# A change to a kernel

A Trainium2 kernel in raw Bass. Each change is traced through the code before it is run; then its result is given, and at the end why.

## The kernel

This version passes the check below. Parts that the changes do not touch are left out, as marked.

~~~python
from contextlib import ExitStack, contextmanager
import concourse.bass as bass
from concourse import mybir
F32 = mybir.dt.float32
I32 = mybir.dt.int32
BF16 = mybir.dt.bfloat16
ALU = mybir.AluOpType
ACT = mybir.ActivationFunctionType
AX_X = mybir.AxisListType.X
P = 128
CH = 7
GT = 14
OH = 8
WIN = 448
LN_EPS = 1e-05
BN_EPS = 1e-05
class Chain:
    def __init__(self, eng, sem):
        self.eng, self.sem, self.n, self.steps = eng, sem, 0, 0
    def __call__(self, ins):
        ins.then_inc(self.sem, 1)
# ... lines 22 to 25 left out
        base, before = self.n, self.steps
# ... lines 27 to 31 left out
def gnn_ffn(nc, x, src, dst, edge_weight, g_W1, g_b1, g_W2, g_b2, g_gamma, g_beta,
            gate_w, gate_b, e_W1, e_b1, e_W2, e_b2, out):
    N, D = x.shape
    E = src.shape[0]
    NX, _, H = e_W1.shape
    KC = D // P
    HC = H // P
    NT = -(-N // P)
    TAIL = N - (NT - 1) * P
    NP = NT * P
    NCH = NT // CH
    ET = -(-E // (P * 2 * GT)) * 2 * GT
    NG = ET // GT
    RB = -(-(ET + 2 * GT) // P)
    EC = RB * P
# ... lines 47 to 50 left out
    FT = (2 * N + NX * (P - 1)) // P
# ... lines 52 to 54 left out
    total = nc.dram_tensor("total_rows", (NP + P, D), F32, kind="Internal").ap()
    with ExitStack() as ctx:
        def sb(name, cols, dt=F32):
            return ctx.enter_context(nc.sbuf_tensor(name, [P, cols], dt))
        def sem(name):
            return ctx.enter_context(nc.semaphore(name))
        X = sb("X", NT * D)
        ACC = sb("ACC", KC * NP)
        arena = sb("arena", NX * (KC * H + HC * D))
        acc = ACC[:, :].rearrange("p (c n) -> p c n", c=KC)
# ... lines 65 to 69 left out
        G = arena[:, 0:at]
        S = arena[:, at:at + 2 * GT * P]
# ... lines 72 to 74 left out
        LO = arena[:, at:at + 2 * OH * P]
        at += 2 * OH * P
        HI = arena[:, at:at + 2 * OH * NT]
# ... lines 78 to 95 left out
        tile_i = early(NG).bitcast(I32)
        tile_f = early(2 * NG)
        assert at <= KC * NP
# ... lines 99 to 106 left out
        T8 = NT * NX
        XN = late(2 * CH * DX)
        prob, sel1, sel2, sA, sB = [late(T8) for _ in range(5)]
        pos, texp_f, texp_i = late(2 * NT), late(FT), late(FT, I32)
        choice = late(4 * NT)
        tile_b = late(2 * NT, BF16)
        pos_i = prob[:, 0:2 * NT].bitcast(I32)
        pos_lo, pos_hi = [prob[:, n * NT:(n + 1) * NT].bitcast(BF16) for n in (2, 3)]
        slot_i = prob[:, 4 * NT:4 * NT + FT].bitcast(I32)
        ffn_at = at
        hot_lo = [late(CH * P, BF16) for _ in range(2)]
        hot_hi = [late(3 * CH * FT, BF16) for _ in range(2)]
        end = at
        at = ffn_at
        xs = late(4 * DX)
# ... lines 122 to 129 stand in the diff
        gstg = sb("gstg", 2, I32)
        iota = sb("iota", WIN)
        offs = sb("offs", NW)
        dcol = sb("dcol", NW)
        ident, before, ones, not_pad = [sb(n, P) for n in ("ident", "before", "ones", "not_pad")]
        zeros = sb("zeros", D)
        turns = sb("turns", 4)
        tmp = sb("tmp", 2 * D)
        rank8, place, spare = sb("rank8", NX), sb("place", 1), sb("spare", 1)
        iota7 = tmp[:, 0:CH * P // 2].bitcast(BF16)
        tile_at = sb("tile_at", FT)
        W1g, W2g = sb("W1g", KC * D), sb("W2g", KC * D)
        gw = sb("gw", KC * NX)
        b1g, b2g, gam, bet = [sb(n, D) for n in ("b1g", "b2g", "gam", "bet")]
        gb = sb("gb", NX)
# ... lines 145 to 150 stand in the diff
        b1rows, sd_b = ln, mean_b
        red, cw1, cw2 = sb("red", NT), sb("cw1", NT), sb("cw2", NT)
        valid = sb("valid", NT)
        nmean, ssq = valid, red
        cap, capx, endx = sb("cap", NX), sb("capx", NX), sb("endx", NX)
        cap_i = sb("cap_i", NX, I32)
        pstg = sb("pstg", 8, I32)
        wab, wcol = sb("wab", 4), sb("wcol", 4)
        dscr = sb("dscr", 1)
        psum = ctx.enter_context(nc.psum_tensor("psum", [P, 8, 512], F32))
        def bank(b, cols, n=1):
            return psum[:, b:b + n, :].rearrange("p b f -> p (b f)")[:, 0:cols]
        ld_edges, ld_const, ld_exp = sem("ld_edges"), sem("ld_const"), sem("ld_exp")
        ld_x = [sem(f"ld_x{n}") for n in range(NCH)]
# ... lines 165 to 179 left out
        gathered = [sem(f"gathered{n}") for n in range(2 * GT)]
        s_ready, summed, added, agg_done = sem("s_ready"), sem("summed"), sem("added"), sem("agg_done")
        gen_staged, gen_turn, gen_gathered = sem("gen_staged"), sem("gen_turn"), sem("gen_gathered")
        sem_gen_chain, fast_chain = sem("gen_chain"), sem("fast_chain")
        ffn_turn, ffn_turn2 = sem("ffn_turn"), sem("ffn_turn2")
# ... lines 185 to 190 stand in the diff
        lmax_set, exp_done = sem("lmax_set"), sem("exp_done")
        member_set, rank_done, pos_set = sem("member_set"), sem("rank_done"), sem("pos_set")
        xn_ready, choice_set, choice_in = sem("xn_ready"), sem("choice_set"), sem("choice_in")
        xn_stored = [sem(f"xn_stored{n}") for n in range(2)]
        total_set, iota7_set = sem("total_set"), sem("iota7_set")
# ... lines 196 to 205 left out
        Q = NT
        SLOT_CH = [(NCH + 1) // 2, NCH // 2]
        FFN_TURNS = (FT - 6) // 4
        Y_DVE = 4
        def four_by_four(eng, step):
            for j in range(4):
                step(j, j)
            with eng.Fori(1, FFN_TURNS) as i:
                for u in range(4):
# ... lines 215 to 220 stand in the diff
            return table[bass.ds(c * (CH * P), tiles * P), :].rearrange("(t p) d -> p t d", p=P)
        def tile3(ap, n=CH):
            return ap.rearrange("p (t d) -> p t d", t=n)
        with nc.Block() as block:
            @block.sync
            def _(sp):
                for a, r in ((src, src_row), (dst, dst_row), (edge_weight, w_row)):
                    sp.dma_start(r[:, 0:EFULL * P].rearrange("p (b e) -> p b e", b=EFULL),
                                 a[0:EFULL * P * P].rearrange("(b p e) -> p b e", p=P, e=P)).then_inc(ld_edges, 16)
                sp.wait_ge(r_pad, 3)
                for a, r in ((src, src_row), (dst, dst_row), (edge_weight, w_row)):
                    e0 = EFULL * P * P
                    sp.dma_start(r[0:EROWS, EFULL * P:EC],
                                 a[e0:e0 + EROWS * P].rearrange("(p e) -> p e", e=P)).then_inc(ld_edges, 16)
                    sp.dma_start(r[EROWS:EROWS + 1, EFULL * P:EFULL * P + EREST],
                                 a[e0 + EROWS * P:E].rearrange("(p e) -> p e", p=1)).then_inc(ld_edges, 16)
                for c in range(NCH):
                    if c < NCH - 1:
                        sp.dma_start(tile3(X[:, c * CH * D:(c + 1) * CH * D]), rows_of(x, c)).then_inc(ld_x[c], 16)
                    else:
                        sp.wait_ge(x_pad, 1)
                        t0 = (NT - 1) * D
                        sp.dma_start(tile3(X[:, c * CH * D:t0], CH - 1), rows_of(x, c, CH - 1)).then_inc(ld_x[c], 16)
                        sp.dma_start(X[0:TAIL, t0:t0 + D], x[(NT - 1) * P:N, :]).then_inc(ld_x[c], 16)
                sp.wait_ge(zeros_set, 1)
                sp.dma_start(rows_x[NP:NP + P, 0:D], zeros[:, :]).then_inc(spare_zeroed, 16)
                sp.dma_start(rows_x[NP:NP + P, D:DX], zeros[:, 0:DX - D]).then_inc(spare_zeroed, 16)
                sp.dma_start(total[NP:NP + P, :], zeros[:, :]).then_inc(spare_zeroed, 16)
                def self_loads(layer):
                    for n in range(2):
                        sp.wait_ge(y_stored[n], 16 * SLOT_CH[n] * (layer + 1))
                    if layer:
                        sp.wait_ge(self_turned, 1 + Q * layer)
                    sp.dma_start(self_rows[:, 0:D], y_tab[layer][(NT - 1) * P:NP, :]).then_inc(self_in[0], 16)
                    with sp.Fori(0, (NT - 1) // 2) as i:
                        for h in range(2):
                            u = (h + 1) % 2
                            sp.wait_ge(self_turned, i * 2 + (Q * layer + h + 1))
                            sp.dma_start(self_rows[:, u * D:(u + 1) * D],
                                         y_tab[layer][bass.ds(i * (2 * P) + h * P, P), :]).then_inc(self_in[u], 16)
                for c in range(NCH):
                    sp.wait_ge(y0_dve, Y_DVE * (c + 1))
                    sp.wait_ge(y0_act, (CH - Y_DVE) * (c + 1))
                    sp.dma_start(rows_of(y_tab[0], c), tile3(Y0[:, c * CH * D:(c + 1) * CH * D])).then_inc(y_stored[c % 2], 16)
                self_loads(0)
                for c in range(NCH):
                    sp.wait_ge(y_ready, 1 + CH * (c + 1))
                    r0 = (c % 2) * CH * D
                    sp.dma_start(rows_of(y_tab[1], c), tile3(YR[:, r0:r0 + CH * D])).then_inc(y_stored[c % 2], 16)
                self_loads(1)
                sp.wait_ge(agg_done, 2)
                for e in range(NX):
                    sp.dma_start(w1e[:, e * KC * H:(e + 1) * KC * H].rearrange("p (c h) -> p c h", c=KC),
                                 e_W1[e].rearrange("(c p) h -> p c h", p=P)).then_inc(ld_exp, 16)
# ... lines 275 to 281 stand in the diff
                    sp.wait_ge(choice_in, c + 1)
                    r0 = (c % 2) * CH * DX
                    sp.dma_start(rows_of(rows_x, c), tile3(XN[:, r0:r0 + CH * DX])).then_inc(xn_stored[c % 2], 16)
                sp.wait_ge(added_out, 16 * FT)
                wide = 30
                most = N // (16 * wide) * 16 * wide
                sp.dma_start(out[0:most, :].rearrange("(a b) d -> a (b d)", b=wide),
                             total[0:most, :].rearrange("(a b) d -> a (b d)", b=wide)).then_inc(copied_out, 16)
                sp.dma_start(out[most:N, :], total[most:N, :]).then_inc(copied_out, 16)
                sp.wait_ge(copied_out, 32)
            @block.gpsimd
            def _(pool):
# ... lines 294 to 297 left out
                g.iota(rank8[:, :], [[-1, NX]], base=NX, channel_multiplier=0, allow_small_or_imprecise_dtypes=True)
# ... lines 299 to 301 left out
                g.memset(ident[:, :], 0.0)
                g.memset(before[:, :], 0.0)
                g.memset(ones[:, :], 1.0)
# ... lines 305 to 313 left out
                def take_turn(sem_turn, n, at=0):
                    pool.wait_ge(sem_turn, n)
                    g.tensor_tensor(turns[:, at:at + 1], zeros[:, 0:1], zeros[:, 1:2], ALU.add).then_inc(sem_turn, 1)
                pool.sem_inc(turn, 1)
                pool.sem_inc(gen_turn, 1)
# ... lines 319 to 323 left out
                for layer in range(2):
                    if layer == 1:
                        for c in range(NCH):
                            pool.wait_ge(lin_done, CH * (c + 1))
                            g.memset(acc[:, :, c * CH * P:(c + 1) * CH * P], 0.0).then_inc(acc_zero, 1)
                    for n in range(2):
                        pool.wait_ge(y_stored[n], 16 * SLOT_CH[n] * (layer + 1))
                    with pool.If(general == 0):
                        with pool.Fori(0, NG // 2) as i:
# ... lines 333 to 340 left out
                    with pool.Else():
                        with pool.Fori(0, ET) as i:
                            pool.wait_ge(gen_staged, i + (ET * layer + 1))
                            take_turn(gen_turn, i + (ET * layer + 1))
# ... lines 345 to 355 stand in the diff
                       allow_small_or_imprecise_dtypes=True)
                g.iota(tile_b.rearrange("p (k t) -> p k t", k=2), [[0, 2], [1, NT]], base=0, channel_multiplier=0,
                       allow_small_or_imprecise_dtypes=True).then_inc(iota7_set, 1)
                pool.wait_ge(choice_set, 1)
                for c in range(NCH):
                    if c >= 2:
                        pool.wait_ge(xn_stored[c % 2], 16 * (c // 2))
                    g.tensor_copy(tile3(XN[:, (c % 2) * CH * DX:(c % 2 + 1) * CH * DX])[:, :, D:DX],
# ... lines 364 to 368 left out
                pool.wait_ge(total_set, 16 * NCH)
# ... lines 370 to 374 left out
                def scatter_add(n, u):
                    pool.wait_ge(a_staged, n + 1)
                    pool.wait_ge(ys_ready, n + 1)
                    if not isinstance(n, int) or n:
                        pool.wait_ge(added_out, n * 16)
                    take_turn(ffn_turn2, n + 1, 2)
                    pool.indirect_dma_start(total, bass.IndirectOffsetOnAxis(pstg[:, 4 + u:5 + u], 0),
                                            ys[:, u * D:(u + 1) * D], None, compute_op=ALU.add).then_inc(added_out, 16)
                pool.sem_inc(ffn_turn, 1)
                pool.sem_inc(ffn_turn2, 1)
# ... lines 385 to 392 left out
            def _(act):
# ... lines 394 to 406 left out
                for c in range(NCH):
                    act.wait_ge(ld_x[c], 32 if c == NCH - 1 else 16)
# ... lines 409 to 412 left out
                    for t in tiles:
                        chain(a.activation(tmp[:, 0:D], X[:, t * D:(t + 1) * D], ACT.Square, bias=nmean[:, t:t + 1],
                                           accum_out=ssq[:, t:t + 1]))
                a.activation(tmp[:, D:D + 1], tmp[:, 0:1], ACT.Identity).then_inc(moments_set, 1)
                act.wait_ge(deg_var, 1)
                a.activation(rstd[:, :], rstd[:, :], ACT.Sqrt).then_inc(deg_sd, 1)
# ... lines 419 to 421 left out
                for c in range(NCH):
                    for j in range(Y_DVE, CH):
                        t = CH * c + j
                        a.activation(Y0[:, t * D:(t + 1) * D], X[:, t * D:(t + 1) * D], ACT.Identity,
                                     bias=nb[:, t:t + 1], scale=sc[:, t:t + 1]).then_inc(y0_act, 1)
                act.sem_inc(y_ready, 1)
                for c in range(NCH):
                    for j in range(CH):
# ... lines 430 to 432 left out
                        act.wait_ge(lin_used, 1 + t + 1)
                        a.activation(YR[:, n * D:(n + 1) * D], tmp[:, (j % 2) * D:(j % 2 + 1) * D], ACT.Relu,
                                     scale=dinv[:, t:t + 1]).then_inc(y_ready, 1)
                with act.Fori(0, NCH) as c:
# ... lines 437 to 461 stand in the diff
                for c in range(NCH):
                    if c >= 2:
                        act.wait_ge(xn_stored[c % 2], 16 * (c // 2))
                    for j in range(CH):
                        n, t = (c % 2) * CH + j, CH * c + j
                        a.activation(XN[:, n * DX:n * DX + D], X[:, t * D:(t + 1) * D], ACT.Identity,
                                     bias=nmr[:, t:t + 1], scale=rstd[:, t:t + 1]).then_inc(xn_ready, 1)
                def gelu(j, slot):
                    e = act.value_load(texp_i[0:1, bass.ds(j, 1)], min_val=0, max_val=NX - 1)
                    act.wait_ge(h_done, j + 1)
                    if not isinstance(j, int) or j >= 1:
                        act.wait_ge(o_done, j)
                    for c in range(HC):
                        ins = a.activation(hT[:, slot * H + c * P:slot * H + (c + 1) * P],
                                           psum[:, 2 + slot, c * P:(c + 1) * P], ACT.Gelu,
                                           bias=b1e[:, bass.ds(e * HC + c, 1)])
                    ins.then_inc(h_act, 1)
                def ffn_step(j, u):
                    if not isinstance(j, int) or j + 1 < FT:
                        gelu(j + 1, (u + 1) % 2)
                    act.wait_ge(yb_ready, j + 1)
                    if not isinstance(j, int) or j >= 4:
                        act.wait_ge(added_out, (j - 3) * 16)
                    a.activation(ys[:, u * D:(u + 1) * D], yb[:, (u % 2) * D:(u % 2 + 1) * D], ACT.Copy,
                                 scale=wcol[:, u:u + 1]).then_inc(ys_ready, 1)
# ... lines 487 to 490 left out
            def _(dve):
# ... lines 492 to 494 left out
                v.memset(src_row[:, last0:EC], 0).then_inc(r_pad, 1)
                v.memset(dst_row[:, last0:EC], N - 1).then_inc(r_pad, 1)
                v.memset(w_row[:, last0:EC], 0.0).then_inc(r_pad, 1)
                v.memset(X[:, (NT - 1) * D:NT * D], 0.0).then_inc(x_pad, 1)
                v.memset(zeros[:, :], 0.0).then_inc(zeros_set, 1)
                dve.sem_inc(oh_free, 2)
                dve.sem_inc(self_added, 2)
# ... lines 502 to 509 stand in the diff
                dve.wait_ge(edges_turned, 1)
                v.tensor_copy(dstT[:, :], bank(0, EC, 2)).then_inc(dstT_set, 1)
                chain(v.tensor_copy(dint[:, :], bank(0, EC, 2)))
                dve.wait_ge(base_bc, 1)
                chain(v.tensor_scalar(base_f[:, :], bank(6, NG), float(NP - P), None, ALU.min))
                chain(v.tensor_copy(base_i[:, :], base_f[:, :]))
                chain(v.tensor_tensor(dst_rel[:, 0:ET].rearrange("p (g t) -> p g t", t=GT),
                                      dstT[:, 0:ET].rearrange("p (g t) -> p g t", t=GT),
                                      base_f[:, :].unsqueeze(2).broadcast_to([P, NG, GT]), ALU.subtract))
                v.tensor_reduce(bad[:, 0:1], dst_rel[:, 0:ET], AX_X, ALU.max)
                chain(v.tensor_reduce(bad[:, 1:2], dst_rel[:, 0:ET], AX_X, ALU.min))
                chain(v.tensor_scalar(bad[:, 2:3], bad[:, 0:1], float(P - 1), None, ALU.is_gt))
                v.tensor_scalar(bad[:, 3:4], bad[:, 1:2], 0.0, bad[:, 2:3], ALU.is_lt, ALU.add).then_inc(bad_set, 1)
# ... lines 523 to 525 left out
                v.tensor_scalar(dst_lo[:, :].bitcast(I32), dint[:, :], P - 1, None, ALU.bitwise_and)
                v.tensor_scalar(dst_hi[:, :].bitcast(I32), dint[:, :], P.bit_length() - 1, None, ALU.logical_shift_right)
# ... lines 528 to 530 left out
                v.tensor_copy(lo_b, dst_lo[:, :].bitcast(I32))
                chain(v.tensor_copy(dint[:, :].bitcast(F32), dst_hi[:, :].bitcast(I32)))
                v.tensor_scalar(tiles2[:, :, 1], tiles2[:, :, 0], 1.0, None, ALU.add)
# ... lines 534 to 552 left out
                with dve.If(general == 0):
# ... lines 554 to 564 left out
                    for h in range(2):
                        ins = v.tensor_copy(sums[:, 6 * (NG + h):6 * (NG + h + 1)], bank(2 + h, 6))
                    chain_fast(ins)
                    v.tensor_reduce(deg_cols, sums[:, 12:6 * (NG + 2)].rearrange("p (g k) -> p g k", k=3), AX_X,
                                    ALU.add).then_inc(deg_summed, 1)
# ... lines 570 to 574 left out
                with dve.Else():
                    gen_chain(v.tensor_copy(dst_lo[:, :], dst_lo[:, :].bitcast(I32)))
                    gen_chain(v.tensor_copy(dst_hi[:, :], dint[:, :].bitcast(F32)))
                    with dve.Fori(0, ET // (2 * OH)) as i:
                        for h in range(2):
                            dve.wait_ge(oh_free, i * 2 + (h + 1))
                            for j in range(OH):
# ... lines 582 to 585 left out
                                v.tensor_scalar(HI[:, n * NT:(n + 1) * NT], iota[:, 0:NT], dst_hi[:, bass.ds(t, 1)],
                                                wT[:, bass.ds(t, 1)], ALU.is_equal, ALU.mult).then_inc(hi_ready, 1)
# ... lines 588 to 596 left out
                v.tensor_scalar(rstd[:, :], ssq[:, :], 1.0 / D, LN_EPS, ALU.mult, ALU.add).then_inc(deg_var, 1)
# ... lines 598 to 608 left out
                v.tensor_tensor(nb[:, :], nmr[:, :], dinv[:, :], ALU.mult).then_inc(sc_set, 1)
                dve.wait_ge(sc_set, 1)
                for c in range(NCH):
                    for j in range(Y_DVE):
                        t = CH * c + j
                        v.tensor_scalar(Y0[:, t * D:(t + 1) * D], X[:, t * D:(t + 1) * D], sc[:, t:t + 1],
                                        nb[:, t:t + 1], ALU.mult, ALU.add).then_inc(y0_dve, 1)
                def add_self(layer, n, t, u):
                    dve.wait_ge(self_turned, n + (1 + Q * layer + 1))
                    a = acc[:, :, bass.ds(t * P, P)]
                    v.tensor_tensor(a, a, bank(4 + u, D).rearrange("p (c n) -> p c n", c=KC),
                                    ALU.add).then_inc(self_added, 1)
                def aggregate(layer):
                    dve.wait_ge(acc_zero, 1 + NCH * layer)
# ... lines 623 to 625 left out
                    with dve.If(general == 0):
                        for h in range(2):
                            v.tensor_copy(stg[:, h * GT:(h + 1) * GT], srcT[:, h * GT:(h + 1) * GT]).then_inc(staged, 1)
                        def group(i, h, own):
                            k = i * 2 + h
                            for j in range(GT):
                                n = h * GT + j
                                t = i * (2 * GT) + n
                                v.tensor_scalar(S[:, n * P:(n + 1) * P], iota[:, 0:P], dst_rel[:, bass.ds(t, 1)],
                                                wT[:, bass.ds(t, 1)], ALU.is_equal, ALU.mult).then_inc(s_ready, 1)
# ... lines 636 to 640 left out
                            v.tensor_copy(stg[:, h * GT:(h + 1) * GT],
                                          srcT[:, bass.ds(k * GT + 2 * GT, GT)]).then_inc(staged, 1)
                            if own:
                                dve.wait_ge(self_added, k + (Q * layer + 4))
                            a = acc[:, :, bass.ds(b, P)]
                            v.tensor_tensor(a, a, psum[:, 2 * h:2 * h + 2, 0:P], ALU.add).then_inc(added, 1)
                        dve.wait_ge(self_added, Q * layer + 3)
# ... lines 648 to 654 left out
                    with dve.Else():
                        with dve.Fori(0, OWN) as i:
                            for h in range(2):
                                add_self(layer, i * 2 + (h + 1), i * 2 + h, (h + 1) % 2)
                        dve.wait_ge(self_added, 2 + Q * (layer + 1))
                        with gen_chain.loop(ET, 1) as i:
                            v.tensor_copy(gstg[:, 0:1], srcT[:, bass.ds(i, 1)]).then_inc(gen_staged, 1)
                            gen_chain(v.tensor_scalar(dcol[:, :], offs[:, :], dstT[:, bass.ds(i, 1)], None, ALU.add))
                            for w in range(NW):
                                v.tensor_scalar(S[:, 0:WIN], iota[:, :], dcol[:, w:w + 1], wT[:, bass.ds(i, 1)],
                                                ALU.is_equal, ALU.mult).then_inc(gen_s, 1)
                                dve.wait_ge(gen_summed, i * NW + (ET * NW * layer + w + 1))
                                dve.wait_ge(gen_added, i * NW + (ET * NW * layer + w + 1))
                                a = acc[:, :, w * WIN:(w + 1) * WIN]
                                v.tensor_tensor(a, a, psum[:, 0:2, 0:WIN], ALU.add).then_inc(gen_added, 1)
# ... lines 670 to 672 left out
                with dve.Fori(0, NCH) as c:
                    for j in range(CH):
                        q = c * CH + j
                        dve.wait_ge(lin_done, q + 1)
                        dve.wait_ge(y_ready, prior(q, j))
                        v.scalar_tensor_tensor(out=tmp[:, (j % 2) * D:(j % 2 + 1) * D], in0=bank(6 + j % 2, D),
# ... lines 679 to 684 stand in the diff
                        dve.wait_ge(lin_done, q + (Q + 1))
                        v.scalar_tensor_tensor(out=acc[:, :, bass.ds(q * P, P)],
                                               in0=bank(6 + j % 2, D).rearrange("p (c n) -> p c n", c=KC),
                                               scalar=dinv[:, bass.ds(q, 1)],
# ... lines 689 to 717 stand in the diff
                    chain(v.tensor_copy(dscr[:, :], zeros[:, 0:1]))
                    chain(v.tensor_copy(mv[:, bass.ds(c * 2 * CH, 2 * CH)], mv7[:, :]))
                v.tensor_scalar(rstd[:, :], var, LN_EPS, None, ALU.add).then_inc(ln2_var, 1)
                dve.wait_ge(ln2_sd, 1)
                chain(v.reciprocal(mask[:, :], rstd[:, :]))
                chain(v.tensor_copy(rstd[:, :], mask[:, :]))
                v.scalar_tensor_tensor(out=nmr[:, :], in0=mean, scalar=-1.0, in1=rstd[:, :], op0=ALU.mult,
                                       op1=ALU.mult).then_inc(ln2_set, 1)
# ... lines 726 to 733 stand in the diff
                    return ap[:, :].unsqueeze(2).broadcast_to([P, NT, NX])
                def per_expert(ap):
                    return ap[:, :].unsqueeze(1).broadcast_to([P, NT, NX])
                def tt(o, i0, i1, op):
                    chain(v.tensor_tensor(o, i0, i1, op))
                dve.wait_ge(logit_done, 1)
                tt(by_tile(prob), bank(2, T8).rearrange("p (t e) -> p t e", e=NX), per_expert(gb), ALU.add)
# ... lines 741 to 743 left out
                chain(v.tensor_reduce(red[:, :], by_tile(prob), AX_X, ALU.add))
                chain(v.reciprocal(cw1[:, :], red[:, :]))
                tt(by_tile(prob), by_tile(prob), per_tile(cw1), ALU.mult)
                for sel, cw in ((sel1, cw1), (sel2, cw2)):
                    chain(v.tensor_reduce(cw[:, :], by_tile(prob), AX_X, ALU.max))
                    tt(by_tile(sA), by_tile(prob), per_tile(cw), ALU.is_equal)
                    tt(by_tile(sA), by_tile(sA), per_expert(rank8), ALU.mult)
# ... lines 751 to 754 left out
                    v.tensor_scalar(by_choice[:, :, k + 1], red[:, :], -1.0, float(NX), ALU.mult, ALU.add)
# ... lines 756 to 759 left out
                v.tensor_copy(dscr[:, :], zeros[:, 0:1]).then_inc(choice_set, 1)
# ... lines 761 to 763 left out
                v.tensor_tensor(by_tile(prob), by_tile(sA), per_tile(valid), ALU.mult).then_inc(member_set, 1)
# ... lines 765 to 797 left out
                for c in range(2 * NCH):
                    if c >= 2:
                        dve.wait_ge(hot_used, c - 1)
                    rows = slice(c * CH, (c + 1) * CH)
# ... lines 802 to 808 left out
                    v.tensor_tensor(hi[:, 2], hi[:, 0], tile_b[:, rows].unsqueeze(1).broadcast_to([P, FT, CH]),
                                    ALU.mult).then_inc(hot_ready, 1)
# ... lines 811 to 826 left out
                def take_in(j, u):
# ... lines 828 to 831 left out
                    for k in range(2):
                        w = u * DX + D + 2 * k
                        v.tensor_scalar(wab[:, k:k + 1], xs[:, w + 1:w + 2], texp_f[:, bass.ds(j, 1)],
                                        xs[:, w:w + 1], ALU.is_equal, ALU.mult).then_inc(row_weights, 1)
# ... lines 836 to 838 left out
                    v.tensor_tensor(wcol[:, u:u + 1], wab[:, 0:1], wab[:, 1:2], ALU.add).then_inc(row_weights, 1)
# ... lines 840 to 846 left out
                def ffn_step(j, u):
                    static = isinstance(j, int)
# ... lines 849 to 857 left out
                    v.tensor_tensor(yb[:, (u % 2) * D:(u % 2 + 1) * D], bank(4 + u % 2, D),
                                    b2e[:, bass.ds(e * D, D)], ALU.add).then_inc(yb_ready, 1)
                for n in range(4):
                    v.tensor_copy(pstg[:, n:n + 1], slot_i[:, n:n + 1]).then_inc(g_staged, 1)
                dve.wait_ge(ld_exp, 16 * 2 * NX)
                take_in(0, 0)
                take_in(1, 1)
                four_by_four(dve, ffn_step)
            @block.tensor
# ... lines 867 to 874 stand in the diff
                    for b in range(RB):
                        ins = m.transpose(bank(2 * n, EC, 2)[:, b * P:(b + 1) * P], rows[:, b * P:(b + 1) * P], ident[:, :])
                    ins.then_inc(edges_turned, 1)
                pe.wait_ge(edge_f, 1)
                turn_edges(0, dst_rowf)
                pe.wait_ge(dstT_set, 1)
                m.matmul(bank(6, NG), ones[0:1, :], dstT[0:1, 0:ET:GT], start=True, stop=True).then_inc(base_bc, 1)
# ... lines 882 to 885 left out
                m.matmul(bank(6, 1), ones[:, :], bad[:, 3:4], start=True, stop=True).then_inc(bad_sum, 1)
# ... lines 887 to 889 left out
                m.transpose(bank(6, NX * HC), b1rows[0:NX * HC, 0:P], ident[0:NX * HC, 0:NX * HC]).then_inc(b1_turned, 1)
                with pe.If(general == 0):
                    with pe.Fori(0, NG // 2) as i:
                        for h in range(2):
                            pe.wait_ge(lob_ready, i * 2 + (h + 1))
                            hot = lob[:, h * GT * P:(h + 1) * GT * P].rearrange("p (n t) -> p n t", t=GT)
                            for j in range(GT):
                                ins = m.matmul(bank(2 + h, 6), hot[:, :, j],
                                               w_group[:, (h * GT + j) * 6:(h * GT + j + 1) * 6],
                                               start=(j == 0), stop=(j == GT - 1))
                            ins.then_inc(oh_free, 1)
                    pe.wait_ge(deg_summed, 1)
                    m.transpose(bank(0, P)[0:2 * NG, :], deg_cols, ident[:, :])
                    m.transpose(bank(1, P)[0:2 * NG, :], tile_f[:, :], ident[:, :]).then_inc(deg_turned, 1)
# ... lines 904 to 906 left out
                with pe.Else():
                    m.matmul(bank(7, NT), ident[:, :], zeros[:, 0:NT], start=True, stop=False, skip_group_check=True)
                    with pe.Fori(0, ET // (2 * OH)) as i:
                        for h in range(2):
                            for j in range(OH):
                                n = h * OH + j
                                pe.wait_ge(hi_ready, i * (2 * OH) + (n + 1))
                                ins = m.matmul(bank(7, NT), LO[:, n * P:(n + 1) * P], HI[:, n * NT:(n + 1) * NT],
                                               start=False, stop=False, skip_group_check=True)
                            ins.then_inc(oh_free, 1)
                    m.matmul(bank(7, NT), ident[:, :], zeros[:, 0:NT], start=False, stop=True,
                             skip_group_check=True).then_inc(deg_done, 1)
                def turn_self(layer, n, u, loads):
                    pe.wait_ge(self_in[u], loads)
                    pe.wait_ge(self_added, n + (Q * layer + 1))
                    for k in range(KC):
                        ins = m.transpose(bank(4 + u, D)[:, k * P:(k + 1) * P],
                                          self_rows[:, u * D + k * P:u * D + (k + 1) * P], ident[:, :])
                    ins.then_inc(self_turned, 1)
                def aggregate(layer):
                    pe.wait_ge(sc_set, 1)
                    turn_self(layer, 0, 0, 16 * ((OWN + 1) * layer + 1))
                    with pe.If(general == 0):
                        def group(i, h, own):
# ... lines 931 to 935 left out
                            for j in range(GT):
# ... lines 937 to 939 left out
                                for c in range(KC):
                                    ins = m.matmul(bank(2 * h + c, P), G[:, n * D + c * P:n * D + (c + 1) * P],
                                                   S[:, n * P:(n + 1) * P], start=(j == 0), stop=(j == GT - 1))
                            ins.then_inc(summed, 1)
# ... lines 944 to 949 left out
                    with pe.Else():
                        with pe.Fori(0, OWN) as i:
# ... lines 952 to 954 left out
                        with pe.Fori(0, ET) as i:
                            pe.wait_ge(gen_gathered, i * 16 + (16 * ET * layer + 16))
                            for w in range(NW):
                                pe.wait_ge(gen_s, i * NW + (ET * NW * layer + w + 1))
                                pe.wait_ge(gen_added, i * NW + (ET * NW * layer + w + 1))
                                for c in range(KC):
                                    ins = m.matmul(bank(c, WIN), G[:, c * P:(c + 1) * P], S[:, 0:WIN],
                                                   start=True, stop=True)
                                ins.then_inc(gen_summed, 1)
                    pe.wait_ge(agg_done, layer + 1)
                def linear(layer, q, j, W):
                    pe.wait_ge(lin_used, prior(q, j) + Q * layer)
                    for k in range(KC):
                        ins = m.matmul(bank(6 + j % 2, D), acc[:, k, bass.ds(q * P, P)], W[:, k * D:(k + 1) * D],
                                       start=(k == 0), stop=(k == KC - 1))
                    ins.then_inc(lin_done, 1)
                aggregate(0)
                for c in range(NCH):
# ... lines 973 to 1022 stand in the diff
                m.matmul(bank(4, T8), ones[:, :], prob[:, :], start=True, stop=True).then_inc(rank_done, 1)
                for c in range(2 * NCH):
                    pe.wait_ge(hot_ready, c + 1)
                    lo = hot_lo[c % 2].rearrange("p (n t) -> p n t", t=CH)
                    hi = hot_hi[c % 2].rearrange("p (n t) -> p n t", t=CH)
                    for j in range(CH):
                        ins = m.matmul(bank(5, 3 * FT), lo[:, :, j], hi[:, :, j], start=(c + j == 0),
                                       stop=(c == 2 * NCH - 1 and j == CH - 1))
                    ins.then_inc(hot_used, 1)
                m.matmul(bank(3, 8), ident[:, :], zeros[:, 0:8], start=True, stop=True).then_inc(slots_done, 1)
                pe.wait_ge(b1_turned, 2)
                pe.wait_ge(ld_exp, 16 * 2 * NX)
                def expert_of(j):
                    return pe.value_load(texp_i[0:1, bass.ds(j, 1)], min_val=0, max_val=NX - 1)
                def turn_x(j, s4, turn_of_slot):
                    pe.wait_ge(xs_in[s4], turn_of_slot)
                    for k in range(KC):
                        ins = m.transpose(bank(s4 % 2, D)[:, k * P:(k + 1) * P],
                                          xs[:, s4 * DX + k * P:s4 * DX + (k + 1) * P], ident[:, :])
                    ins.then_inc(f_turned, 1)
                def hidden(j, s):
                    pe.wait_ge(w1_staged, j + 1)
                    pe.wait_ge(f_copied, j + 1)
                    for c in range(HC):
                        for k in range(KC):
                            ins = m.matmul(psum[:, 2 + s, c * P:(c + 1) * P],
                                           w1s[:, s * KC * H + k * H + c * P:s * KC * H + k * H + (c + 1) * P],
                                           xsT[:, s * D + k * P:s * D + (k + 1) * P], start=(k == 0), stop=(k == KC - 1))
                    ins.then_inc(h_done, 1)
                def output(j, s, e):
                    pe.wait_ge(h_act, j + 1)
                    for c in range(HC):
                        ins = m.matmul(bank(4 + s, D), hT[:, s * H + c * P:s * H + (c + 1) * P],
                                       w2e[:, bass.ds(e * (HC * D) + c * D, D)], start=(c == 0), stop=(c == HC - 1))
                    ins.then_inc(o_done, 1)
# ... lines 1058 to 1092 left out
~~~

## The check

Each version is built for the chip and then run in the instruction-level simulator with its race detector on. The run must end, and the outputs must be finite and agree with the reference within bounds. A version can fail by a data race, a semaphore race, a deadlock, NaN or inf, wrong values, a read of memory that it has not written, or a refusal by the build. The simulator fills memory that was never written with NaN and refuses most reads of bytes that still belong to an earlier tile.

## Change 1, to the kernel above

~~~diff
--- before.py
+++ after.py
@@ -122,8 +122,11 @@
         xsT, hT, yb, ys = late(2 * D), late(2 * H), late(2 * D), late(4 * D)
         w1s = late(2 * KC * H)
         assert max(at, end) <= KC * NP
-        srcT = sb("srcT", EC, I32)
-        dstT, wT, dst_rel = [sb(n, EC) for n in ("dstT", "wT", "dst_rel")]
+        edge_cols = sb("edge_cols", 4 * EC)
+        srcT = edge_cols[:, 0:EC].bitcast(I32)
+        dstT, wT, dst_rel = [edge_cols[:, n * EC:(n + 1) * EC] for n in (1, 2, 3)]
+        ring = edge_cols[:, 0:2 * CH * D]
+        assert 2 * CH * D <= 4 * EC
         base_f, base_i = sb("base_f", NG), sb("base_i", NG, I32)
         bad, flag_i = sb("bad", 4), sb("flag_i", 4, I32)
         stg = sb("stg", 2 * GT, I32)
@@ -145,6 +148,7 @@
         b2e = sb("b2e", NX * D)
         b1e = sb("b1e", NX * HC)
         deg, dinv, mask, rstd, nmr, sc, nb = [sb(n, NT) for n in ("deg", "dinv", "mask", "rstd", "nmr", "sc", "nb")]
+        col_sums = sb("col_sums", KC)
         stats, mv7, mv = sb("stats", CH * 6), sb("mv7", CH * 2), sb("mv", NT * 2)
         self_rows = ln = sb("ln", 2 * D)
         mean_b, scale_b = sb("mean_b", D), sb("scale_b", D)
@@ -185,6 +189,7 @@
         gen_s, gen_summed, gen_added = sem("gen_s"), sem("gen_summed"), sem("gen_added")
         lin_done, lin_used = sem("lin_done"), sem("lin_used")
         sum_done, centred, sq_ready, sq_used = sem("sum_done"), sem("centred"), sem("sq_ready"), sem("sq_used")
+        diag_set, row_done = sem("diag_set"), sem("row_done")
         bn_var, bn_sd, ln_ready, lb_ready, lb_used = [sem(n) for n in ("bn_var", "bn_sd", "ln_ready", "lb_ready", "lb_used")]
         ln2_var, ln2_sd, ln2_set = sem("ln2_var"), sem("ln2_sd"), sem("ln2_set")
         n_ready, n_turned, n_copied, logit_done = [sem(n) for n in ("n_ready", "n_turned", "n_copied", "logit_done")]
@@ -215,6 +220,10 @@
                     step(i * 4 + u, u)
             for j in range(4 * FFN_TURNS, FT):
                 step(j, j % 4)
+        def slot(n):
+            return ring[:, n * D:(n + 1) * D]
+        def turned(j):
+            return psum[:, 3 + j // 2, (j % 2) * D:(j % 2 + 1) * D]
         def prior(q, j):
             return q + 1 if j == 0 else q
         def rows_of(table, c, tiles=CH):
@@ -275,7 +284,7 @@
                     sp.dma_start(w2e[:, e * HC * D:(e + 1) * HC * D].rearrange("p (c d) -> p c d", c=HC),
                                  e_W2[e].rearrange("(c p) d -> p c d", p=P)).then_inc(ld_exp, 16)
                 for c in range(NCH):
-                    sp.wait_ge(lb_used, 1 + CH * (c + 1))
+                    sp.wait_ge(lb_used, c + 1)
                     sp.dma_start(rows_of(total, c), tile3(X[:, c * CH * D:(c + 1) * CH * D])).then_inc(total_set, 16)
                 for c in range(NCH):
                     sp.wait_ge(xn_ready, CH * (c + 1))
@@ -345,11 +354,10 @@
                             pool.indirect_dma_start(
                                 G[:, 0:D], None, y_tab[layer],
                                 bass.IndirectOffsetOnAxis(gstg[:, 0:1], 0)).then_inc(gen_gathered, 16)
-                with pool.Fori(0, NCH) as c:
-                    for j in range(CH):
-                        q = c * CH + j
-                        pool.wait_ge(ln_ready, q + 1)
-                        a = ln[:, (j % 2) * D:(j % 2 + 1) * D]
+                for c in range(NCH):
+                    for j in range(CH):
+                        pool.wait_ge(ln_ready, c * CH + j + 1)
+                        a = slot(c % 2 * CH + j)
                         g.tensor_tensor(a, a, bet[:, :], ALU.add).then_inc(lb_ready, 1)
                 pool.wait_ge(logit_done, 1)
                 g.iota(iota7.rearrange("p (n t) -> p n t", t=CH), [[1, P], [0, CH]], base=0, channel_multiplier=0,
@@ -437,25 +445,26 @@
                     act.wait_ge(centred, c * 2 + 2)
                     for j in range(CH):
                         q = c * CH + j
-                        act.wait_ge(sq_used, prior(q, j))
-                        a.activation(tmp[:, (j % 2) * D:(j % 2 + 1) * D].rearrange("p (c n) -> p c n", c=KC),
+                        act.wait_ge(sq_used, q + 1)
+                        a.activation(slot(j).rearrange("p (c n) -> p c n", c=KC),
                                      acc[:, :, bass.ds(q * P, P)], ACT.Square).then_inc(sq_ready, 1)
                 act.wait_ge(bn_var, 1)
                 a.activation(sd_b[:, :], sd_b[:, :], ACT.Sqrt).then_inc(bn_sd, 1)
-                with act.Fori(0, NCH) as c:
+                for c in range(NCH):
+                    if c >= 2:
+                        act.wait_ge(lb_used, c - 1)
                     for j in range(CH):
                         q = c * CH + j
-                        act.wait_ge(lb_used, prior(q, j))
-                        a.activation(ln[:, (j % 2) * D:(j % 2 + 1) * D], X[:, bass.ds(q * D, D)], ACT.Identity,
-                                     bias=nmr[:, bass.ds(q, 1)], scale=rstd[:, bass.ds(q, 1)]).then_inc(ln_ready, 1)
+                        a.activation(slot(c % 2 * CH + j), X[:, q * D:(q + 1) * D], ACT.Identity,
+                                     bias=nmr[:, q:q + 1], scale=rstd[:, q:q + 1]).then_inc(ln_ready, 1)
                 act.wait_ge(ln2_var, 1)
                 a.activation(rstd[:, :], rstd[:, :], ACT.Sqrt).then_inc(ln2_sd, 1)
                 act.wait_ge(ln2_set, 1)
                 with act.Fori(0, NCH) as c:
                     for j in range(CH):
                         q = c * CH + j
-                        act.wait_ge(n_turned, prior(q, j))
-                        a.activation(tmp[:, (j % 2) * D:(j % 2 + 1) * D], X[:, bass.ds(q * D, D)], ACT.Identity,
+                        act.wait_ge(n_turned, q + 1)
+                        a.activation(slot(j), X[:, bass.ds(q * D, D)], ACT.Identity,
                                      bias=nmr[:, bass.ds(q, 1)], scale=rstd[:, bass.ds(q, 1)]).then_inc(n_ready, 1)
                 act.wait_ge(lmax_set, 1)
                 a.activation(prob[:, :], prob[:, :], ACT.Exp).then_inc(exp_done, 1)
@@ -502,8 +511,7 @@
                 dve.sem_inc(added, 2)
                 dve.sem_inc(gen_added, 1)
                 dve.sem_inc(lin_used, 1)
-                dve.sem_inc(lb_used, 1)
-                dve.sem_inc(n_copied, 1)
+                dve.sem_inc(n_copied, CH)
                 dve.wait_ge(ld_edges, 16 * LOADS)
                 v.tensor_copy(dst_rowf, dst_row).then_inc(edge_f, 1)
                 v.tensor_copy(src_rowf, src_row).then_inc(edge_f, 1)
@@ -679,6 +687,12 @@
                                                scalar=dinv[:, bass.ds(q, 1)], in1=b1g[:, :],
                                                op0=ALU.mult, op1=ALU.add).then_inc(lin_used, 1)
                 aggregate(1)
+                def row_of_sums(b, n):
+                    chain(v.tensor_copy(col_sums[:, :], bank(b, KC)))
+                    for k in range(KC):
+                        ins = v.tensor_scalar(tmp[:, k * P:(k + 1) * P], ident[:, :], col_sums[:, k:k + 1], None, ALU.mult)
+                    ins.then_inc(diag_set, 1)
+                    dve.wait_ge(row_done, n)
                 with dve.Fori(0, NCH) as c:
                     for j in range(CH):
                         q = c * CH + j
@@ -689,29 +703,37 @@
                                                in1=b2g[:, :].rearrange("p (c n) -> p c n", c=KC),
                                                op0=ALU.mult, op1=ALU.add).then_inc(lin_used, 1)
                 dve.wait_ge(sum_done, 1)
-                chain(v.tensor_scalar(mean_b[:, :], bank(4, D), 1.0 / N, None, ALU.mult))
+                row_of_sums(4, 1)
+                chain(v.tensor_scalar(mean_b[:, :], bank(6, D), 1.0 / N, None, ALU.mult))
                 with dve.Fori(0, NCH) as c:
                     for k in range(KC):
                         a = acc[:, k, bass.ds(c * (CH * P), CH * P)].rearrange("p (t n) -> p t n", n=P)
                         v.tensor_tensor(a, a, mean_b[:, k * P:(k + 1) * P].unsqueeze(1).broadcast_to([P, CH, P]),
                                         ALU.subtract).then_inc(centred, 1)
                 dve.wait_ge(sum_done, 2)
-                v.tensor_scalar(sd_b[:, :], bank(5, D), 1.0 / N, BN_EPS, ALU.mult, ALU.add).then_inc(bn_var, 1)
+                row_of_sums(5, 2)
+                v.tensor_scalar(sd_b[:, :], bank(6, D), 1.0 / N, BN_EPS, ALU.mult, ALU.add).then_inc(bn_var, 1)
                 dve.wait_ge(bn_sd, 1)
                 chain(v.reciprocal(scale_b[:, :], sd_b[:, :]))
                 chain(v.tensor_tensor(scale_b[:, :], scale_b[:, :], gam[:, :], ALU.mult))
                 for c in range(NCH):
-                    for j in range(CH):
-                        q = c * CH + j
-                        a = acc[:, :, bass.ds(q * P, P)]
-                        l = ln[:, (j % 2) * D:(j % 2 + 1) * D]
-                        xt = X[:, bass.ds(q * D, D)]
-                        chain(v.tensor_tensor(a, a, scale_b[:, :].rearrange("p (c n) -> p c n", c=KC), ALU.mult))
-                        dve.wait_ge(lb_ready, q + 1)
-                        chain(v.tensor_tensor(l.rearrange("p (c n) -> p c n", c=KC),
-                                              l.rearrange("p (c n) -> p c n", c=KC), a, ALU.add))
-                        chain(v.scalar_tensor_tensor(out=xt, in0=l, scalar=0.0, in1=xt, op0=ALU.max, op1=ALU.add))
-                        v.bn_stats(stats[:, 6 * j:6 * j + 6], xt).then_inc(lb_used, 1)
+                    n0 = c % 2 * CH * D
+                    l3 = tile3(ring[:, n0:n0 + CH * D])
+                    conv = [acc[:, k, c * CH * P:(c + 1) * CH * P].rearrange("p (t n) -> p t n", n=P) for k in range(KC)]
+                    for k in range(KC):
+                        ins = v.tensor_tensor(conv[k], conv[k], scale_b[:, k * P:(k + 1) * P].unsqueeze(1).broadcast_to(
+                            [P, CH, P]), ALU.mult)
+                    chain(ins)
+                    dve.wait_ge(lb_ready, CH * (c + 1))
+                    for k in range(KC):
+                        ins = v.tensor_tensor(l3[:, :, k * P:(k + 1) * P], l3[:, :, k * P:(k + 1) * P], conv[k], ALU.add)
+                    chain(ins)
+                    xc = X[:, c * CH * D:(c + 1) * CH * D]
+                    chain(v.scalar_tensor_tensor(out=xc, in0=ring[:, n0:n0 + CH * D], scalar=0.0, in1=xc,
+                                                 op0=ALU.max, op1=ALU.add))
+                    for j in range(CH):
+                        ins = v.bn_stats(stats[:, 6 * j:6 * j + 6], xc[:, j * D:(j + 1) * D])
+                    ins.then_inc(lb_used, 1)
                     chain(v.tensor_copy(dscr[:, :], zeros[:, 0:1]))
                     for j in range(CH):
                         v.bn_aggr(mv7[:, 2 * j:2 * j + 2], stats[:, 6 * j:6 * j + 6])
@@ -726,8 +748,8 @@
                 with dve.Fori(0, NCH) as c:
                     for j in range(CH):
                         q = c * CH + j
-                        dve.wait_ge(n_turned, q + 2)
-                        v.tensor_copy(ln[:, (j % 2) * D:(j % 2 + 1) * D], bank(j % 2, D)).then_inc(n_copied, 1)
+                        dve.wait_ge(n_turned, q + (CH + 1))
+                        v.tensor_copy(slot(CH + j), turned(j)).then_inc(n_copied, 1)
                 def by_tile(ap):
                     return ap[:, :].rearrange("p (t e) -> p t e", e=NX)
                 def per_tile(ap):
@@ -867,8 +889,8 @@
             def _(pe):
                 m = nc.tensor
                 pe.sem_inc(self_turned, 1)
-                pe.sem_inc(sq_used, 1)
-                pe.sem_inc(n_turned, 1)
+                pe.sem_inc(sq_used, CH)
+                pe.sem_inc(n_turned, CH)
                 pe.sem_inc(o_done, 1)
                 pe.wait_ge(consts_set, 1)
                 def turn_edges(n, rows):
@@ -973,50 +995,60 @@
                     for j in range(CH):
                         linear(0, CH * c + j, j, W1g)
                 aggregate(1)
-                acc_sum, acc_sq = bank(4, D), bank(5, D)
-                def add_up(total, lhs, rhs, first=False, last=False):
-                    return m.matmul(total.rearrange("p (c n) -> p c n", c=KC), lhs[:, :], rhs,
-                                    start=first, stop=last, skip_group_check=True)
-                z3 = zeros[:, :].rearrange("p (c n) -> p c n", c=KC)
-                add_up(acc_sum, ones, z3, first=True)
-                for c in range(NCH):
-                    for j in range(CH):
-                        q = c * CH + j
-                        if j == 0:
-                            linear(1, q, 0, W2g)
-                        if j + 1 < CH:
-                            linear(1, q + 1, j + 1, W2g)
-                        pe.wait_ge(lin_used, q + (Q + 2))
-                        add_up(acc_sum, ones, acc[:, :, bass.ds(q * P, P)])
-                add_up(acc_sum, not_pad, acc[:, :, (NT - 1) * P:NT * P], last=True).then_inc(sum_done, 1)
-                add_up(acc_sq, ones, z3, first=True)
+                acc_sum, acc_sq = bank(4, KC), bank(5, KC)
+                def add_up(total, rows, col):
+                    for k in range(KC):
+                        ins = m.matmul(total[:, k:k + 1], rows[k], col, start=False, stop=False, skip_group_check=True)
+                    return ins
+                def halves(ap):
+                    return [ap[:, k * P:(k + 1) * P] for k in range(KC)]
+                def edge_of_sums(total, first):
+                    return m.matmul(total, ident[:, :], zeros[:, 0:KC], start=first, stop=not first, skip_group_check=True)
+                def as_row(n):
+                    pe.wait_ge(diag_set, n)
+                    m.matmul(bank(6, D), ones[:, :], tmp[:, 0:D], start=True, stop=True).then_inc(row_done, 1)
+                edge_of_sums(acc_sum, True)
+                for q in range(NT):
+                    if q == 0:
+                        linear(1, 0, 0, W2g)
+                    if q + 1 < NT:
+                        linear(1, q + 1, (q + 1) % CH, W2g)
+                    pe.wait_ge(lin_used, q + (Q + 2))
+                    rows = [acc[:, k, q * P:(q + 1) * P] for k in range(KC)]
+                    add_up(acc_sum, rows, ones[:, 0:1])
+                add_up(acc_sum, rows, not_pad[:, 0:1])
+                edge_of_sums(acc_sum, False).then_inc(sum_done, 1)
+                as_row(1)
+                edge_of_sums(acc_sq, True)
                 with pe.Fori(0, NCH) as c:
                     for j in range(CH):
-                        q = c * CH + j
-                        pe.wait_ge(sq_ready, q + 1)
-                        add_up(acc_sq, ones, tmp[:, (j % 2) * D:(j % 2 + 1) * D].rearrange(
-                            "p (c n) -> p c n", c=KC)).then_inc(sq_used, 1)
-                add_up(acc_sq, not_pad, tmp[:, ((CH - 1) % 2) * D:((CH - 1) % 2 + 1) * D].rearrange(
-                    "p (c n) -> p c n", c=KC), last=True).then_inc(sum_done, 1)
+                        pe.wait_ge(sq_ready, c * CH + (j + 1))
+                        add_up(acc_sq, halves(slot(j)), ones[:, 0:1]).then_inc(sq_used, 1)
+                add_up(acc_sq, halves(slot(CH - 1)), not_pad[:, 0:1])
+                edge_of_sums(acc_sq, False).then_inc(sum_done, 1)
+                as_row(2)
                 def logits(q, j):
-                    pe.wait_ge(n_copied, q + 2)
+                    pe.wait_ge(n_copied, q + (CH + 1))
                     for k in range(KC):
-                        ins = m.matmul(psum[:, 2, bass.ds(q * NX, NX)],
-                                       ln[:, (j % 2) * D + k * P:(j % 2) * D + (k + 1) * P],
+                        ins = m.matmul(psum[:, 2, bass.ds(q * NX, NX)], slot(CH + j)[:, k * P:(k + 1) * P],
                                        gw[:, k * NX:(k + 1) * NX], start=(k == 0), stop=(k == KC - 1))
                     return ins
-                with pe.Fori(0, NCH) as c:
+                def gate_chunk(c, lag):
                     for j in range(CH):
                         q = c * CH + j
                         pe.wait_ge(n_ready, q + 1)
-                        pe.wait_ge(n_copied, prior(q, j))
+                        pe.wait_ge(n_copied, q + 1)
                         for k in range(KC):
-                            ins = m.transpose(bank(j % 2, D)[:, k * P:(k + 1) * P],
-                                              tmp[:, (j % 2) * D + k * P:(j % 2) * D + (k + 1) * P], ident[:, :])
+                            ins = m.transpose(turned(j)[:, k * P:(k + 1) * P], slot(j)[:, k * P:(k + 1) * P], ident[:, :])
                         ins.then_inc(n_turned, 1)
-                        if j > 0:
-                            logits(q - 1, j - 1)
-                    logits(c * CH + (CH - 1), CH - 1)
+                        if j >= lag or not isinstance(c, int):
+                            logits(q - lag, (j - lag) % CH)
+                LAG = 2
+                gate_chunk(0, LAG)
+                with pe.Fori(1, NCH) as c:
+                    gate_chunk(c, LAG)
+                for q in range(NT - LAG, NT):
+                    logits(q, q % CH)
                 m.matmul(bank(3, 8), ident[:, :], zeros[:, 0:8], start=True, stop=True).then_inc(logit_done, 1)
                 pe.wait_ge(member_set, 1)
                 m.matmul(bank(3, T8), before[:, :], prob[:, :], start=True, stop=True)
~~~

### Trace

1. Hunks in order.
 - `edge_cols` replaces srcT/dstT/wT/dst_rel. `ring` aliases its first 2*CH*D columns.
 - New `col_sums` of KC columns, and new semaphores `diag_set`, `row_done`.
 - New helpers `slot(n)` and `turned(j)`. `turned(j)` is PSUM bank 3+j//2, half j%2.
 - sync waits `lb_used` per chunk.
 - gpsimd adds `bet` in `slot(c%2*CH+j)`.
 - scalar squares into `slot(j)`, writes layer-norm tiles to 14 slots, and gate tiles to `slot(j)`.
 - vector changes presets, adds `row_of_sums`, does chunk-wide batch-norm/residual work, and copies `turned(j)` to `slot(CH+j)`.
 - tensor presets `sq_used` and `n_turned` with CH, makes column sums in banks 4 and 5, a row in bank 6, and logits with lag 2.

2. Space and the alias. The four EC-wide buffers become one of 4*EC, so only `col_sums` is new. The `psum[:, 3 + j//2, (j%2)*D:...]` form and `bank(4+u, D)` with KC halves point to D=256, KC=2, so the ring has 3584 columns. The assert needs EC >= 896. E is not printed, so the value of EC cannot be formed; `bank(0, EC, 2)` allows up to 1024. This stays an open, small risk of refusal.

3. Does anything still read edge columns when the ring is first written? The first write is the Square, behind `act.wait_ge(centred, c*2+2)`. `centred` comes from vector after `aggregate(1)`, the last printed reader of srcT, dstT, wT and dst_rel. The tensor engine's read of dstT ended at `base_bc`, which vector waited for. The printed readers are covered.

4. Column sums. `edge_of_sums(acc_sum, True)` has start=True on bank 4 columns 0:2, clearing the bits and writing zero there. Each `add_up` has lhsT = acc tile [128 nodes, 128 features] and rhs ones[:,0:1], giving [128,1] in column k, accumulated. The closing matmul adds zero. The old code used `not_pad` as lhsT for a sum broadcast to every output row, which needs its columns alike, so column 0 should carry the same correction. Its fill is left out. `rows` after the loop is the last tile, as needed.

5. Linear order. q=0: linear(0), linear(1), then wait `lin_used >= Q+2`. At q=6, `linear(1, 7, 0)` waits `prior(7,0)+Q = Q+8`: preset 1, Q from layer 0, and 7 tiles 0..6 used. Tile 6's linear is already issued, so vector can supply it. Bank 6 is shared by j=6 and j=0, and this wait covers that. At q=7, linear(8) waits Q+8 and uses bank 7, last read for tile 5. Last trip q=NT-1 issues no new linear and waits Q+NT+1, the total. No deadlock.

6. Row form. Vector waits `sum_done` 1, chain-copies bank 4 to `col_sums`, multiplies ident by each column into tmp, and increments `diag_set` on the last. Tensor waits `diag_set` 1 and writes ones^T @ diag to bank 6, giving each feature's sum on every partition. Vector waits `row_done` 1 before reading. Bank 6's earlier readers are behind the final `lin_used`. Second use: `diag_set` 2 follows the chained mean_b read of bank 6, and tmp's first reader is behind `row_done` 1. Both semaphores have one incrementer. Operands are legal: one PSUM input, fp32, pointer scalar in SBUF.

7. Squares. Preset 7: scalar at q=0 needs 1, at q=7 needs 8 (tile 0 used), at q=NT-1 needs NT (tile NT-8 used). Slots recycle by 7, so this is exact. The extra `not_pad` read of slot 6 precedes `sum_done` 2, then `bn_var`, then `bn_sd`, so layer-norm writes to slot 6 are ordered.

8. Layer norm. c=0 fills slots 0..6, c=1 slots 7..13, c=2 waits `lb_used >= 1`, meaning chunk 0 done. gpsimd waits `ln_ready` 7c+j+1, vector waits `lb_ready` 7(c+1). The conv multiply, the add and the residual are each chained, and bn_stats reads xc after that. `lb_used` has its preset removed and all three uses count chunks: sync c+1, scalar c-1. sync at the last chunk needs NCH, which is the total. stats is read by bn_aggr, then two chained copies precede the next chunk. Consistent.

9. Gate counts. n_turned preset 7, n_copied preset 7. Scalar tile q waits n_turned q+1; tensor waits n_ready q+1 and n_copied q+1; vector waits n_turned q+8. q=0: 1, 1 and 1, 8. q=7: scalar needs 8 (tile 0 turned), tensor needs n_copied 8 (tile 0 copied). Vector's write of slot 7 for tile 7 waits n_turned 15; logits(0) was issued at q=2, before transpose 7, and matmuls complete in order. Lagged logits at q=7 handle tile 5 with slot CH+5. The tail handles NT-2 and NT-1 with slots 5, 6. Bytes and indices agree and no cycle exists.

10. Gate banks. Before, the transpose used `bank(j % 2, D)`, one tile per bank, and waited for the copy two tiles back. Now turned(0) and turned(1) are bank 3 columns 0:256 and 256:512; turned(2), turned(3) bank 4; turned(4), turned(5) bank 5; turned(6) bank 6. What stops transpose 1 from running while vector reads turned(0)? Transpose 1 waits `n_ready >= 2`, raised by scalar from its own progress (scalar waits only n_turned 2, met by the preset), and `n_copied >= 2`, met by the preset of 7. The copy of tile 0 waits n_turned 8, met after transpose 0. So the copy of bank 3 low half and the write to bank 3 high half are unordered.

11. Does the lag order it? logits(0) waits n_copied 8 but is issued only at j=2, after transpose 1. At q=8, transpose 8 waits n_copied 9, met once tile 1 is copied. logits(5), issued in trip q=7, waits n_copied 13, tile 5. Neither involves the copy of tile 7 in the same bank 3. On the last trip, tiles NT-7 and NT-6 repeat it. The Trainium skill's PSUM page says a TensorE write and a VectorE read on one bank and quadrant at once collide, even on disjoint columns, and calls for guarding by bank. Both accesses cover all 128 partitions, so every quadrant is shared.

12. Other bank sharing: logits write bank 2, with vector reading only after `logit_done`; sums use banks 4 and 5 with reads behind `sum_done`. Only the gate pairs are exposed.

13. Weighing. Values, counts and slot reuse hold in the printed lines. The assert on EC and the fill of not_pad remain unseen. The fault followed to its end is the unordered pair in bank 3 (and 4, 5): vector copy of turned(2m) against the transpose into turned(2m+1). Its bytes are disjoint, so the result depends on the detector treating a PSUM bank as one resource, which the check's chip rules favour. The forecast is a data race through a PSUM bank conflict.

Verdict before the run: it fails with a data race (chance of passing: 34 in 100).

### Result

The version failed with a data race.

~~~text
PsumBankConflict: PSUM bank conflict (core 0): DVE READ(psum) and the earlier PE WRITE(psum) both use PSUM bank 3, partitions 0-31, and nothing orders them: the earlier instruction is PE instruction #4549 and engine DVE is only synchronized with PE instructions through #4547.
Prior Instruction I-8421 :  PE Matmult out=[dt.float32@psum_set+1920:[[4096, 128], [1, 128]]] in=[dt.float32@ident_set:[[128, 128], [1, 128]], dt.float32@edge_cols_set+384:[[3584, 128], [1, 128]]] start_tensor_calc=True stop_tensor_calc=True is_transpose=True tile_size=(128, 128) tile_position=(0, 0)  update:S[n_turned]++1
Current Instruction I-5488 : DVE TensorCopy wait:S[n_turned]>=R[DVE_tmp_5485] out=[dt.float32@edge_cols_set+1792:[[3584, 128], [1, 256]]] in=[dt.float32@psum_set+1536:[[4096, 128], [1, 256]]]  update:S[n_copied]++1
~~~

## Trying a fix

Step 10 found it: offset 1920 is bank 3 column 384, tile 1's second half (I-8421); I-5488 copies tile 0 from 1536, ordered only through #4547. `turned` pairs tiles per bank. A repair must give all seven tiles separate banks; only bank 2 holds logits.

~~~diff
--- before.py
+++ after.py
@@ -224,5 +224,5 @@
             return ring[:, n * D:(n + 1) * D]
         def turned(j):
-            return psum[:, 3 + j // 2, (j % 2) * D:(j % 2 + 1) * D]
+            return bank(j if j < 2 else j + 1, D)
         def prior(q, j):
             return q + 1 if j == 0 else q
~~~

Tiles use banks 0, 1, 3, 4, 5, 6, 7. A bank returns only to tile q+7, whose transpose waits `n_copied >= q + 8`, which counts tile q's copy. Banks 0, 1 and 7 were last read before `ln2_set`, which precedes `n_ready`. The last logits wait for every copy before bank 3 is written again. Counts and space are unchanged. A fault hidden in the later, partly unseen stages is the main remaining risk. Chance of passing: 87 in 100.

The patched version passed the check.

The patch cures the fault: the check passes with each of the seven tiles in its own bank, though the patched version was not run on a chip. It adds no wait and gives up only the packing that left banks 0, 1 and 7 unused here. The cause's "must give all seven tiles separate banks" is too strong: making each transpose wait for its bank neighbour's copy would also order the pairs.

## Why change 1 failed

The rule is the one that step 11 takes from the Trainium skill's PSUM page: a TensorE write and a VectorE read must be ordered by bank and quadrant, whichever columns they touch.

Before the change, `bank(j % 2, D)` held one tile, and `prior(q, j)` on `n_copied` made each transpose wait until that bank's last tile was copied.

By that page an actual overlap raises an error and mostly gives the reader wrong data, so on a chip the copied tile could be wrong if the two overlap (not run).

The trace in hindsight. The forecast was right. Step 10 decided it, naming bank 3 and the exact pair of the message; step 11 correctly shows that the lagged logits come too late.

Step 9 is false in "The tail handles NT-2 and NT-1 with slots 5, 6": `logits` reads `slot(CH + j)`, so these are slots 12 and 13. Step 10's "waited for the copy two tiles back" fails at j=0, where `prior` gives q+1 and the wait covers the tile just before. The verdict rests on neither.

Step 2's doubt is settled: the message prints a row of 3584 for `edge_cols`, so EC is 896 and the assert holds with equality. Step 4 leans on the left-out fill of `not_pad`; the patched version, with the same sums, answers that for the check. Step 13's doubt whether the detector treats a bank as one resource is closed by the message.

To carry over. When a change deepens a PSUM pipeline by packing two tiles in a bank, check that one engine's accesses of one tile, reads and writes alike, are ordered against another engine's accesses of its bank neighbour wherever the two share a 32-partition quadrant, counting semaphore presets; disjoint columns do not protect.
